# A change to a kernel

A Trainium2 kernel in Tile. Each change is traced through the code before it is run; then its result is given, and at the end why.

## The inputs

The reference program's inputs, by name, type and shape:

~~~text
x: float32 [4, 512, 256]
ctx_2048: float32 [4, 1024, 512]
mask_S_fk1: float32 [512]
mask_S_fk0: float32 [512]
L0_xattn_Wq: float32 [256, 1024]
L0_xattn_Wk: float32 [512, 1024]
L0_xattn_Wv: float32 [512, 1024]
L0_xattn_Wo: float32 [1024, 256]
L0_xattn_bo: float32 [256]
L0_xattn_token_indices_A: int32 [2]
L0_xattn_token_indices_B: int32 [2]
L1_xattn_wq: float32 [256, 256]
L1_xattn_wk: float32 [512, 64]
L1_xattn_wv: float32 [512, 64]
L1_xattn_wo: float32 [256, 256]
L1_xattn_norm_w: float32 [256]
L2_xattn_Wq: float32 [256, 1024]
L2_xattn_Wk: float32 [512, 1024]
L2_xattn_Wv: float32 [512, 1024]
L2_xattn_Wo: float32 [1024, 256]
L2_xattn_bo: float32 [256]
L2_xattn_token_indices_A: int32 [2]
L2_xattn_token_indices_B: int32 [2]
L3_xattn_Wq: float32 [256, 1024]
L3_xattn_Wk: float32 [512, 1024]
L3_xattn_Wv: float32 [512, 1024]
L3_xattn_Wo: float32 [1024, 256]
L3_xattn_bo: float32 [256]
L3_xattn_token_indices_A: int32 [2]
L3_xattn_token_indices_B: int32 [2]
~~~

## The kernel

This version passes the check below. Parts that the changes do not touch are left out, as marked.

~~~python
from contextlib import ExitStack
import concourse.bass as bass
import concourse.tile as tile
from concourse import mybir
from concourse.masks import make_identity
from concourse._compat import with_exitstack
FP = mybir.dt.float32
BF = mybir.dt.bfloat16
I32 = mybir.dt.int32
AF = mybir.ActivationFunctionType
ALU = mybir.AluOpType
AX = mybir.AxisListType
PSUM = bass.MemoryType.PSUM
P = 128
B, S, C = 4, 512, 256
T, CT = 1024, 512
NI = S // P
NT = T // P
KC = C // P
KT = CT // P
EPS = 1e-5
SUPPRESS = 20.0
class Group:
    def __init__(self, **kw):
        self.__dict__.update(kw)
        self.masked = self.l != 1
        self.w = {}
        self.rows = [slice(64 * j, 64 * (j + 1)) for j in range(2)]
        self.name = f"{self.l}_{self.b}_{self.u}"
def units(b):
    out = []
    for l in range(4):
        for u in range(8):
            out.append(
                Group(l=l, b=b, u=u, p=u, r=u // 2 ^ 1, h=u % 2, first=u == 0, last=u == 7)
            )
    return out
MASKED_TURNS = (
# ... lines 39 to 41 left out
GROUPED_TURNS = (
# ... lines 43 to 45 left out
CONTEXT_STEPS = ((1, 2, 3, 4), (5, 5, 6, 6), (7, 7, 8, 8))
def order():
    batches = [units(b) for b in range(B)]
    steps = []
    for turns in zip(MASKED_TURNS, GROUPED_TURNS):
        steps.append([None if s == "." else batches[int(s)].pop(0) for s in turns])
        assert all(g is None or g.masked == (n == 0) for n, g in enumerate(steps[-1]))
    assert not any(batches)
    return steps
@with_exitstack
def kernel_body(ctx: ExitStack, tc: tile.TileContext, a: dict, out: bass.AP):
    nc = tc.nc
    def pool(name, **kw):
        return ctx.enter_context(tc.tile_pool(name=name, bufs=1, **kw))
# ... lines 60 to 62 left out
    def t_(shape, tag, name, bufs=1, dtype=FP):
        return sb.tile(shape, dtype, tag=tag, name=name, bufs=bufs)
    ps_all = ps.tile([P, 8, S], FP, tag="ps", name="ps")
    given_back = dict.fromkeys(range(8), 0)
    returns = [0]
    tabled = [False]
    class Place:
        def __init__(self, width=2, last=2, among=(4, 5, 6, 7)):
            free = given_back
            if width == 2:
# ... lines 73 to 75 left out
                at = min(whole, key=lambda n: max(free[n], free[n + 1]))
            elif tabled[0] and any(n in free for n in among):
                at = min((n for n in among if n in free), key=lambda n: free[n])
            else:
                at = min(free, key=lambda n: free[n] + (2 if n ^ 1 in free else 0))
            self.banks = range(at, at + width)
            for n in self.banks:
                del free[n]
            self.ap = ps_all[:, at : at + width, :].rearrange("p n q -> p (n q)")
        def back(self, late=0):
            returns[0] += 1
            for n in self.banks:
                given_back[n] = returns[0] + late
    st_all = t_([P, 3, NT + 1, 2 * S], "st", "st")
    sets_free = [0, 1, 2]
    def st_slot(n):
        return st_all[:, n // (NT + 1), n % (NT + 1), :]
    def take_set(g):
        g.set = sets_free.pop(sets_free.index(min(sets_free)))
        g.st = [st_slot((NT + 1) * g.set + t) for t in range(NT)]
        g.mx = st_slot((NT + 1) * g.set + NT)
    def give_set(g):
        sets_free.append(g.set)
    ctx.enter_context(tc.manual_schedule())
    ident = t_([P, P], "ident", "ident")
    make_identity(nc, ident)
    ones = t_([P, P], "ones", "ones")
    nc.vector.memset(ones, 1.0)
    eps = t_([P, 1], "eps", "eps")
    nc.vector.memset(eps, EPS)
    def one_row(j):
        t = ident[:, j : j + 1]
        return t
    part = t_([P, 5], "part", "part")
    for n in range(3):
        nc.vector.tensor_tensor(part[:, n : n + 1], one_row(n), one_row(3 + n), ALU.add)
        nc.vector.tensor_tensor(part[:, n : n + 1], part[:, n : n + 1], one_row(64 + n), ALU.add)
        nc.vector.tensor_tensor(part[:, n : n + 1], part[:, n : n + 1], one_row(67 + n), ALU.add)
    for n in range(2):
        nc.vector.reduce_sum(part[:, 3 + n : 4 + n], ident[:, 3 * n : 3 * n + 3], axis=AX.X)
        rest = t_([P, 1], "rest", f"rest{n}")
        nc.vector.reduce_sum(rest, ident[:, 64 + 3 * n : 64 + 3 * n + 3], axis=AX.X)
        nc.vector.tensor_tensor(part[:, 3 + n : 4 + n], part[:, 3 + n : 4 + n], rest, ALU.add)
    aug_q = t_([P, S], "aug_q", "aug_q", dtype=BF)
    aug_k = {}
    MASKED = (0, 2, 3)
    NX = 4 * len(MASKED)
    FAR = 4.0 * T
    rank = t_([P, NX], "rank", "rank")
    key_rows = {}
    def order_keys():
        tok_i = t_([1, NX], "tok_i", "tok_i", dtype=I32)
        tok_f = t_([P, NX], "tok_f", "tok_f")
        for i, l in enumerate(MASKED):
            for j, n in enumerate("AB"):
                at = 4 * i + 2 * j
                (nc.sync, nc.scalar)[j].dma_start(
                    out=tok_i[:, at : at + 2],
                    in_=a[f"L{l}_xattn_token_indices_{n}"].rearrange("(o n) -> o n", o=1),
                )
        nc.vector.memset(tok_f, 0.0)
        nc.vector.tensor_copy(tok_f[0:1, :], tok_i)
        tok_place = Place(1)
        tok_all = tok_place.ap[:, 0:NX]
        nc.tensor.matmul(tok_all, lhsT=ones, rhs=tok_f, start=True, stop=True)
        def room(n, k=NX):
            return st_slot(17)[:, n * 256 : n * 256 + k]
        def square(n):
            return room(n, NX * NX).rearrange("p (j i) -> p j i", i=NX)
        def of_j(t):
            return t.rearrange("p (j o) -> p j o", o=1).to_broadcast([P, NX, NX])
        def of_i(t):
            return t.rearrange("p (o i) -> p o i", o=1).to_broadcast([P, NX, NX])
        tok, valid, first, far = (st_slot(17)[:, 768 + NX * n : 768 + NX * (n + 1)] for n in range(4))
        pos, key = t_([P, NT], "pos", "pos"), t_([P, NT], "key", "key")
        col, some = t_([P, 1], "col", "col"), t_([P, 4], "some", "some")
        before = square(0)
        nc.gpsimd.iota(
            before, pattern=[[1, NX], [-1, NX]], base=0, channel_multiplier=0,
            allow_small_or_imprecise_dtypes=True,
        )
        nc.gpsimd.iota(
            pos, pattern=[[P, NT]], base=0, channel_multiplier=1, allow_small_or_imprecise_dtypes=True
        )
        nc.vector.tensor_copy(tok, tok_all)
        tok_place.back()
        nc.vector.tensor_scalar(far, tok, 0.0, float(T), ALU.is_lt, ALU.mult)
        nc.vector.tensor_tensor(tok, tok, far, ALU.add)
        nc.vector.tensor_scalar(valid, tok, 0.0, None, ALU.is_ge)
        nc.vector.scalar_tensor_tensor(valid, tok, float(T), valid, ALU.is_lt, ALU.mult)
        same = square(1)
        nc.vector.tensor_tensor(same, of_j(tok), of_i(tok), ALU.is_equal)
        nc.vector.scalar_tensor_tensor(same, before, 0.5, same, ALU.is_gt, ALU.mult)
        nc.vector.tensor_reduce(first, same, AX.X, ALU.max)
        nc.vector.scalar_tensor_tensor(first, first, 0.5, valid, ALU.is_lt, ALU.mult)
        nc.vector.tensor_tensor(same, of_j(tok), of_i(tok), ALU.is_gt)
        nc.vector.tensor_tensor(same, same, of_i(first), ALU.mult)
        nc.vector.reduce_sum(rank, same, axis=AX.X)
        nc.vector.reduce_sum(some[:, 0:1], first, axis=AX.X)
        nc.vector.tensor_tensor(far, tok, rank, ALU.subtract)
        nc.vector.scalar_tensor_tensor(far, far, -FAR, first, ALU.add, ALU.mult)
        nc.vector.tensor_scalar(far, far, FAR, None, ALU.add)
# ... lines 178 to 199 left out
    def load_masks():
        def st_tile(name, shape, _n=[8]):
            _n[0] += 1
            return st_slot(_n[0])[:, 0 : shape[1]]
        m = st_tile("mask", (P, S))
        nc.vector.memset(m, 0.0)
        for j in range(2):
            for n, name in enumerate(("mask_S_fk1", "mask_S_fk0")):
                nc.sync.dma_start(
                    out=m[64 * j + 3 * n : 64 * j + 3 * n + 3, :], in_=a[name].partition_broadcast(3)
                )
        nc.vector.tensor_scalar(m, m, 1.0, SUPPRESS, ALU.subtract, ALU.mult)
        total = st_tile("mask_total", (P, S))
        nc.vector.memset(total, 0.0)
        for n in range(3):
            low = st_tile(f"mask_bf{n}", (P, S)).bitcast(BF)[:, 0:S]
            nc.vector.tensor_copy(low, m)
            wide = st_tile(f"mask_wide{n}", (P, S))
            nc.vector.tensor_copy(wide, low)
            nc.vector.scalar_tensor_tensor(
                total, wide, part[:, n : n + 1], total, ALU.mult, ALU.add
            )
            if n < 2:
                nc.vector.tensor_tensor(m, m, wide, ALU.subtract)
        nc.vector.tensor_copy(aug_q, total)
    def make_keys():
        key = st_slot(15)[:, 0:P]
        nc.gpsimd.iota(
            key, pattern=[[1, P]], base=0, channel_multiplier=0, allow_small_or_imprecise_dtypes=True
        )
        for i, l in enumerate(MASKED):
            at = []
            for j in range(2):
                t = st_slot(15 + i // 2)[:, (1 + 2 * (i % 2) + j) * P : (2 + 2 * (i % 2) + j) * P]
                one, two = (rank[:, 4 * i + 2 * j + n : 4 * i + 2 * j + n + 1] for n in range(2))
                nc.vector.tensor_scalar(t, key, one, None, ALU.is_equal)
                nc.vector.scalar_tensor_tensor(t, key, two, t, ALU.is_equal, ALU.max)
                at.append(t)
            nc.vector.scalar_tensor_tensor(at[0], at[1], 0.5, at[0], ALU.is_lt, ALU.mult)
            nc.vector.tensor_scalar(at[0], at[0], part[:, 3:4], None, ALU.mult)
            aug_k[l] = t_([P, P], f"aug_k{l}", f"aug_k{l}", dtype=BF)
            nc.vector.scalar_tensor_tensor(
                aug_k[l], at[1], part[:, 4:5], at[0], ALU.mult, ALU.add
            )
    columns = {}
    def load_column(name):
        t = t_([P, KC], "col" + name, "col" + name)
        nc.sync.dma_start(out=t, in_=a[name].rearrange("(k p) -> p k", p=P))
        columns[name] = t
    xs = {}
    ctx_kept = {
        b: dr.tile([P, KT, T], FP, tag=f"kept{b}", name=f"kept{b}", bufs=1) for b in range(B)
    }
    ctx_half, ctx_whole = {}, {}
    def new_half(b, n):
        ctx_half[b, n] = t_([P, KT, S], f"ctx{n}", f"ctx{n}_{b}")
    def fetch_half(b, n):
        new_half(b, n)
        nc.sync.dma_start(out=ctx_half[b, n], in_=ctx_kept[b][:, :, n * S : (n + 1) * S])
    def fetch_whole(b):
        at = sets_free.pop(sets_free.index(max(sets_free)))
        ctx_whole[b] = at, st_all[:, at, 0:KT, :]
        nc.sync.dma_start(out=ctx_whole[b][1], in_=ctx_kept[b])
    def drop_whole(b):
        sets_free.append(ctx_whole.pop(b)[0])
    x_all = t_([P, 4, KC, S], "x", "x")
    x_free, x_at = [0, 1, 2, 3], {}
    def new_state(l, b):
        x_at[l, b] = x_free.pop(0)
        xs[l, b] = x_all[:, x_at[l, b]]
        return xs[l, b]
    def drop_state(l, b):
        x_free.append(x_at[l, b])
    def load_parts(b, first):
        at_slot = [-1]
        def raw_tile(name, shape):
            if not first:
                return t_(list(shape), "stage", name)
            at_slot[0] += 1
            return st_slot(at_slot[0]).rearrange("p (i c) -> p i c", i=shape[1])
        def part_x():
            raw = raw_tile(f"xraw{b}", (P, NI, C))
            nc.sync.dma_start(out=raw, in_=a["x"][b].rearrange("(i p) c -> p i c", p=P))
            def rest():
                x = new_state(0, b)
                w = Place()
                m = w.ap
                for kc in range(KC):
                    for i in range(NI):
                        nc.tensor.transpose(
                            m[:, kc * S + i * P : kc * S + (i + 1) * P],
                            raw[:, i, kc * P : (kc + 1) * P], ident,
                        )
                return lambda: (nc.scalar.copy(x, m.rearrange("p (k q) -> p k q", q=S)), w.back())
            return rest
        def part_ctx(n):
# ... lines 296 to 301 left out
            for i in range(2):
                nc.gpsimd.indirect_dma_start(
                    out=raw[:, i, :], out_offset=None,
                    in_=a["ctx_2048"].rearrange("b t c -> (b t) c"),
                    in_offset=bass.IndirectOffsetOnAxis(
                        ap=key_rows[b][:, 2 * n + i : 2 * n + i + 1], axis=0
                    ),
                )
            def rest():
                w = Place()
                m = w.ap
                for k in range(KT):
                    for i in range(2):
                        nc.tensor.transpose(
                            m[:, (2 * k + i) * P : (2 * k + i + 1) * P],
                            raw[:, i, k * P : (k + 1) * P], ident,
                        )
                def evacuate():
                    if first:
                        if n % 2 == 0:
                            new_half(b, n // 2)
                        here = ctx_half[b, n // 2][:, :, n % 2 * 2 * P : (n % 2 + 1) * 2 * P]
                    else:
                        here = st_slot(19 + 2 * (n % 2)).rearrange("p (k q) -> p k q", k=KT)
                    nc.scalar.copy(here, m.rearrange("p (k q) -> p k q", q=2 * P))
                    w.back()
                    nc.sync.dma_start(
                        out=ctx_kept[b][:, :, 2 * n * P : 2 * (n + 1) * P], in_=here
                    )
# ... lines 331 to 333 left out
        return [part_x] + context if first else context + [part_x]
    def w_tile(g, n, kk, bufs):
        return t_([P, kk, P], f"w{n}", f"w{n}_{g.name}", bufs=bufs)
    def load_pair(n, q, halves=(slice(0, 2),), queue=nc.sync):
        g = masked[2 * q]
        w = t_([P, KT, 2 * P], f"w{n}", f"w{n}_{g.name}")
        for j, each in enumerate(masked[2 * q : 2 * q + 2]):
            each.w[n] = w[:, :, j * P : (j + 1) * P]
            each.w[n + "2"] = w
        def part(of):
            at = slice(of.start * P, of.stop * P)
            queue.dma_start(
                out=w[:, :, at],
                in_=a[f"L{g.l}_xattn_W{n}"][:, (g.p + of.start) * P : (g.p + of.stop) * P].rearrange(
                    "(k p) c -> p k c", p=P
                ),
            )
        return [lambda of=of: part(of) for of in halves]
    def load_grouped(g, n):
        if n == "k":
            w = t_([P, NT, P], "v1", f"wk_{g.name}")[:, 0 : KT // 2, :]
        else:
            room = t_([P, S], "o1", f"wv_{g.name}")
            w = room[:, 0 : S // 2]
            g.wqs = [t_([P, KC, P], "wq1", f"wq1_{g.name}")]
            g.wqs.append(room[:, S // 2 : S].rearrange("p (k c) -> p k c", c=P))
        w = w.rearrange("p k c -> p (k c)") if n == "k" else w
        g.w[n] = w.rearrange("p (k c) -> p k c", c=64)
        if n == "v":
            for i in range(2):
                for k in range(KC):
                    nc.sync.dma_start(
                        out=g.wqs[i][:, k, :].rearrange("p (g r) -> p g r", r=32),
                        in_=a["L1_xattn_wq"][k * P : (k + 1) * P, :].rearrange(
                            "p (g r) -> p g r", r=64
                        )[:, :, 32 * i : 32 * (i + 1)],
                    )
        nc.sync.dma_start(
            out=g.w[n], in_=a[f"L1_xattn_w{n}"].rearrange("(k p) c -> p k c", p=P)
        )
    def load_q(g):
        if g.masked:
            g.wq = w_tile(g, "q", KC, 2)
            nc.sync.dma_start(
                out=g.wq,
                in_=a[f"L{g.l}_xattn_Wq"][:, g.p * P : (g.p + 1) * P].rearrange("(k p) c -> p k c", p=P),
            )
    def load_o(g):
        if g.masked or g.u % 4 == 3:
            g.wo = t_([P, C], "wo", f"wo_{g.name}", bufs=4)
        if g.masked:
            nc.sync.dma_start(out=g.wo, in_=a[f"L{g.l}_xattn_Wo"][g.p * P : (g.p + 1) * P, :])
        elif g.u % 4 == 3:
            for i in range(4):
                at = 64 * i + 16 * g.r
                nc.sync.dma_start(out=g.wo[32 * i : 32 * (i + 1), :], in_=a["L1_xattn_wo"][at : at + 32, :])
    kts, qts = ([t_([P, S], f"{n}{h}", f"{n}{h}") for h in range(2)] for n in ("kt1", "qt1"))
    q_kept = [
        [dr.tile([S // 8, S], FP, tag=f"q{r}{h}", name=f"q{r}{h}", bufs=1) for h in range(2)]
        for r in range(4)
    ]
    o_kept = dr.tile([P, S], FP, tag="o_kept", name="o_kept", bufs=1)
    def clear_grouped():
        for h in range(2):
            nc.gpsimd.memset(kts[h], 0.0)
            nc.gpsimd.memset(qts[h], 0.0)
        for r in range(4):
            for h in range(2):
                nc.sync.dma_start(out=q_kept[r][h], in_=qts[h][0:64, :])
    def spare(b, n):
        at = (NT + 1) * ctx_whole[b][0] + KT + n // 2
        return st_slot(at)[:, n % 2 * S : (n % 2 + 1) * S]
    def fetch_queries(g):
        for h in range(2):
            for odd in range(2):
                nc.sync.dma_start(out=qts[h][64 * odd : 64 * (odd + 1), :], in_=q_kept[g.r][h])
    gq = {}
    def k_half(g, n):
        k_part(g, n, 0)
        return k_part(g, n, 1)
    def k_part(g, n, part):
        if not g.masked:
            return k_grouped(g, part)
        if n == 0 and part == 0:
            g.kt = t_([P, T], "kt", f"kt_{g.name}", bufs=2)
        if part == 0:
            g.k_place = Place(1)
        w = g.k_place
        m = w.ap
        for k in (2 * part, 2 * part + 1):
            nc.tensor.matmul(
                m, lhsT=g.w["k"][:, k, :], rhs=ctx_half[g.b, n][:, k, :],
                start=(k == 0), stop=(k == KT - 1),
            )
        if part:
            return lambda: (nc.scalar.copy(g.kt[:, n * 512 : (n + 1) * 512], m), w.back())
    def k_grouped(g, part):
        if part == 0:
            g.k_place = Place(1)
        w = g.k_place
        m = w.ap
        for k in (2 * part, 2 * part + 1):
            for odd in range(2):
                nc.tensor.matmul(
                    m[64 * odd : 64 * (odd + 1), :], lhsT=g.w["k"][:, k, :],
                    rhs=ctx_whole[g.b][1][:, k, :].rearrange("p (i e q) -> p e i q", e=2, q=P)[:, odd],
                    start=(k == 0), stop=(k == KT - 1),
                )
        def evacuate():
            here = spare(g.b, 0)
            nc.scalar.copy(here, m)
            w.back()
            for h in range(2):
                for odd in range(2):
                    for j in range(2):
                        there = 64 * odd + 32 * j
                        at = 64 * odd + 16 * (2 * h + j)
                        nc.sync.dma_start(out=kts[h][there : there + 16, :], in_=here[at : at + 16, :])
        if part:
            return evacuate
    def v_pair(g, n, half):
        if n == 0 and half == 0:
            pair_v = t_([P, NT, 2 * P], "v", f"v_{g.name}")
            for j in range(2):
                masked[g.n + j].v = pair_v[:, :, j * P : (j + 1) * P]
            g.v2 = pair_v
        if half == 0:
            g.v_place = Place(1)
        w = g.v_place
        m = w.ap
        t = 2 * n + half
        for k in range(KT):
            nc.tensor.matmul(
                m[:, half * 2 * P : (half + 1) * 2 * P],
                lhsT=ctx_half[g.b, t // 4][:, k, t % 4 * P : (t % 4 + 1) * P], rhs=g.w["v2"][:, k, :],
                start=(k == 0), stop=(k == KT - 1),
            )
        if half:
            return lambda: (
                nc.scalar.copy(
                    g.v2[:, 2 * n : 2 * n + 2, :], m.rearrange("p (t q) -> p t q", q=2 * P)
                ),
                w.back(),
            )
    early = [True]
    def small(n, shape):
        if early[0] and n == 5:
            return t_([P, KC, S], "xn", f"first{len(turns)}_{len(early)}")
        at = (22 if early[0] else 18) + n
        return st_slot(at).rearrange("p (i c) -> p i c", c=shape)
    def parts_of_context(b):
        a11, a12 = (ctx_half[b, 0][:, 2 * j : 2 * j + 2, :] for j in range(2))
        a21, a22 = (ctx_half[b, 1][:, 2 * j : 2 * j + 2, :] for j in range(2))
        return a11, a12, a21, a22, *(small(n, S) for n in range(4))
    def combine_context(b):
        a11, a12, a21, a22, s1, s2, s3, s4 = parts_of_context(b)
        for out_, x, y, op in (
            (s1, a21, a22, ALU.add), (s2, s1, a11, ALU.subtract),
            (s3, a11, a21, ALU.subtract), (s4, a12, s2, ALU.subtract),
        ):
            nc.gpsimd.tensor_tensor(out_, x, y, op)
    def parts_of_weights(w):
        b11, b12 = (w[:, 0:2, j * P : (j + 1) * P] for j in range(2))
        b21, b22 = (w[:, 2:4, j * P : (j + 1) * P] for j in range(2))
        t = small(4, P)
        return b11, b12, b21, b22, *(t[:, 2 * n : 2 * n + 2, :] for n in range(4))
    def combine_weights(w):
        b11, b12, b21, b22, t1, t2, t3, t4 = parts_of_weights(w)
        for out_, x, y in ((t1, b12, b11), (t2, b22, t1), (t3, b22, b12), (t4, b21, t2)):
            nc.gpsimd.tensor_tensor(out_, x, y, ALU.subtract)
    def seven_products(b, w, is_keys, out_of):
        a11, a12, _, a22, s1, s2, s3, s4 = parts_of_context(b)
        b11, _, b21, b22, t1, t2, t3, t4 = parts_of_weights(w)
        both = small(5, S)
        first, fifth = both[:, 0, :], both[:, 1, :]
        at = {}
        def product(place, left_, right, opens=False, ends=False):
            if opens:
                at[place] = Place(1)
            m = at[place].ap
            n = 0
            for t in range(1 if is_keys else NI):
                q = slice(t * P, (t + 1) * P)
                for k in range(2):
                    nc.tensor.matmul(
                        m if is_keys else m[:, q],
                        lhsT=right[:, k, :] if is_keys else left_[:, k, q],
                        rhs=left_[:, k, :] if is_keys else right[:, k, :],
                        start=opens and n == 0, stop=ends and k == 1 and t == (0 if is_keys else NI - 1),
                        skip_group_check=True,
                    )
                    n += 1
            return m
        def like(t):
            return t if is_keys else t.rearrange("p (t q) -> p t q", q=P)
        def one():
            m = product("a", a11, b11, True)
            return lambda: nc.scalar.copy(first, m)
        def five():
            m = product("e", s1, t1, True)
            return lambda: nc.scalar.copy(fifth, m)
        def six():
            m = product("a", s2, t2)
            return lambda: nc.scalar.copy(at["e"].ap, m)
        def two():
            m = product("f", a12, b21, True, True)
            return lambda: (
                nc.vector.tensor_tensor(out_of(0, 0), like(m), like(first), ALU.add),
                at["f"].back(),
            )
        def seven():
            m = product("a", s3, t3)
            return lambda: nc.scalar.copy(out_of(1, 1), like(m))
        def add_fifth(i):
            nc.gpsimd.tensor_tensor(out_of(i, 1), out_of(i, 1), like(fifth), ALU.add)
        def three():
            m = product("e", s4, b22, ends=True)
            return lambda: (nc.scalar.copy(out_of(0, 1), like(m)), at["e"].back(), add_fifth(0))
        def four():
            m = product("a", a22, t4, ends=True)
            return lambda: (nc.scalar.copy(out_of(1, 0), like(m)), at["a"].back(), add_fifth(1))
        return [(1.75, each) for each in (one, five, six, two, seven, three, four)]
    def fast_keys(one, two):
        def out_of(half, unit):
            if not hasattr(one, "kt"):
                for g in (one, two):
                    g.kt = t_([P, T], "kt", f"kt_{g.name}", bufs=2)
            return (one, two)[unit].kt[:, half * S : (half + 1) * S]
        return seven_products(one.b, one.w["k2"], True, out_of)
    def fast_values(g):
        def out_of(half, unit):
            if not hasattr(g, "v2"):
                pair_v = t_([P, NT, 2 * P], "v", f"v_{g.name}")
                for j in range(2):
                    masked[g.n + j].v = pair_v[:, :, j * P : (j + 1) * P]
                g.v2 = pair_v
            return g.v2[:, NI * half : NI * (half + 1), unit * P : (unit + 1) * P]
        return seven_products(g.b, g.w["v2"], False, out_of)
    def clear_values(g):
        g.v = t_([P, NT, P], "v1", f"v_{g.name}")
        nc.gpsimd.memset(g.v, 0.0)
    def v_quarter(g, n):
        if n == 0:
            g.v_place = Place(1)
        w = g.v_place
        m = w.ap
        for t in range(2 * n, 2 * n + 2):
            for k in range(KT):
                nc.tensor.matmul(
                    m[:, t * 64 : (t + 1) * 64],
                    lhsT=ctx_whole[g.b][1][:, k, t * P : (t + 1) * P], rhs=g.w["v"][:, k, :],
                    start=(k == 0), stop=(k == KT - 1),
                )
        def evacuate():
            v = g.v.rearrange("p t (g d) -> p t g d", d=32)
            nc.scalar.copy(v[:, :, :, 0:16], m.rearrange("p (t g d) -> p t g d", g=4, d=16))
            w.back()
            nc.scalar.copy(
                v[:, :, :, 16:17], ones[:, 0:32].rearrange("p (t g o) -> p t g o", t=8, o=1)
            )
        if n == 3:
            return evacuate
    def project_q(g):
        g.qt = t_([P, S], "qt", f"qt_{g.name}", bufs=2)
        x = xs[g.l, g.b]
        w = Place(1)
        m = w.ap
        for k in range(KC):
            nc.tensor.matmul(m, lhsT=g.wq[:, k, :], rhs=x[:, k, :], start=(k == 0), stop=(k == KC - 1))
        if g.last:
            drop_state(g.l, g.b)
        def evacuate():
            nc.scalar.mul(g.qt, m, 0.125)
            w.back()
        return evacuate
    def grouped_q(g, i):
        x = gq[g.b, "xn"]
        w = Place(1)
        m = w.ap
        for k in range(KC):
            nc.tensor.matmul(m, lhsT=g.wqs[i][:, k, :], rhs=x[:, k, :], start=(k == 0), stop=(k == KC - 1))
        def evacuate():
            here = spare(g.b, 2 + i)
            nc.scalar.mul(here, m, 0.25)
            w.back()
            for r in range(2):
                for n in range(4):
                    at = 32 * n + 16 * r
                    nc.sync.dma_start(
                        out=q_kept[2 * i + r][n // 2][32 * (n % 2) : 32 * (n % 2) + 16, :],
                        in_=here[at : at + 16, :],
                    )
            if i == 0:
                fetch_queries(g)
        return evacuate
    def reciprocal_rows(out_, in_, room):
        turned = room[:, 0:S]
        short = t_([P, S // 32, 1], "short", f"short{len(turns)}")
        turns.append(0)
        nc.vector.transpose(turned, in_)
        nc.vector.reciprocal(short, turned.rearrange("p (c r) -> p c r", r=32)[:, :, 0:1])
        nc.vector.transpose(
            out_.rearrange("p (c r) -> p c r", r=32), short.to_broadcast([P, S // 32, 32])
        )
    turns = []
    def norm_square(b):
        gq[b, "xn"] = t_([P, KC, S], "xn", f"xn{b}")
        nc.scalar.activation(gq[b, "xn"], xs[1, b], AF.Square)
    def rms_norm(b, room):
        x, xn, nw = xs[1, b], gq[b, "xn"], columns["L1_xattn_norm_w"]
        w = Place(1)
        m = w.ap
        for k in range(KC):
            nc.tensor.matmul(m, lhsT=ones, rhs=xn[:, k, :], start=(k == 0), stop=(k == KC - 1))
        def evacuate():
            inv = t_([P, S], "stage", f"inv{b}")
            nc.scalar.activation(inv, m, AF.Sqrt, bias=eps, scale=1.0 / C)
            w.back()
            reciprocal_rows(inv, inv, room)
            for k in range(KC):
                nc.vector.scalar_tensor_tensor(
                    xn[:, k, :], x[:, k, :], nw[:, k : k + 1], inv, ALU.mult, ALU.mult
                )
        return evacuate
    def logits_pair(g, i):
        ws = [Place(), Place()]
        for odd in range(2):
            for j in range(2):
                rows = slice(64 * odd + 32 * j, 64 * odd + 32 * (j + 1))
                nc.tensor.matmul(
                    ws[odd].ap[:, j * S : (j + 1) * S], lhsT=g.kt[rows, i * P : (i + 1) * P],
                    rhs=g.qt[rows, :], start=True, stop=True,
                )
        for odd, w in enumerate(ws):
            t = 2 * i + odd
            nc.scalar.copy(g.st[t], w.ap)
            if tabled[0]:
                w.back()
                block_max(g, t)
            elif t == 0:
                g.mx_place = w
            else:
                w.back()
                top = g.mx_place.ap
                nc.vector.tensor_tensor(top, top, g.st[t], ALU.max)
    def scores(g):
        take_set(g)
        if not tabled[0]:
            g.mx_place = Place()
        for t in range(NT):
            w = g.mx_place if t == 0 and not tabled[0] else Place(last=4)
            m = w.ap
            keys = slice(t * P, (t + 1) * P)
            for j in range(2):
                nc.tensor.matmul(
                    m[:, j * S : (j + 1) * S], lhsT=g.kt[g.rows[j], keys], rhs=g.qt[g.rows[j], :],
                    start=True, stop=t > 0,
                )
            if t == 0:
                for j in range(2):
                    nc.tensor.matmul(
                        m[:, j * S : (j + 1) * S], lhsT=aug_k[g.l][g.rows[j], keys],
                        rhs=aug_q[g.rows[j], :], start=False, stop=True,
                    )
            nc.scalar.copy(g.st[t], m)
            if tabled[0]:
                w.back()
                block_max(g, t)
            elif t:
                w.back()
                top = g.mx_place.ap
                nc.vector.tensor_tensor(top, top, g.st[t], ALU.max)
    def place_out(g, width=1):
        g.place = Place(width)
        g.po, g.psum = g.place.ap[:, 0:S], g.place.ap[:, S:]
    def attend(g, blocks=range(NT)):
        for t in blocks:
# ... lines 711 to 722 left out
    def keep_even(g):
        if g.h == 0:
            gq[g.b, "o"] = t_([P, S], "o1", f"o1_{g.name}")
        nc.scalar.copy(gq[g.b, "o"][64 * g.h : 64 * (g.h + 1), :], g.po[0:64, :])
    def keep_odd(g):
        half = gq[g.b, "o"][64 * g.h : 64 * (g.h + 1), :]
        nc.vector.tensor_tensor(half, half, g.po[64:128, :], ALU.add)
        if g.h == 0:
            g.place.back()
    tops = t_([P, NT, 32], "tops", "tops")
    def over_quarter(out_, of, op):
        nc.vector.tensor_reduce(
            out_, of.rearrange("p (b x) -> p b x", x=32), AX.X, op, apply_transpose=True
        )
    def block_max(g, t):
        over_quarter(tops[:, t, :], g.st[t], ALU.max)
# ... lines 739 to 763 left out
    def max_everywhere(g):
        if not g.masked:
            g.mb = g.mx
        else:
            if not tabled[0]:
                g.mb_place = Place()
            g.mb = g.mb_place.ap
        nc.vector.transpose(
            g.mb.rearrange("p (b r) -> p b r", r=32), g.every.to_broadcast([P, 2 * S // 32, 32])
        )
    def subtract(g, t):
        if not g.masked:
            nc.gpsimd.tensor_tensor(g.st[t], g.st[t], g.mb, ALU.subtract)
            return
        nc.vector.tensor_tensor(g.st[t], g.st[t], g.mb, ALU.subtract)
        if t == NT - 1:
            g.mb_place.back()
    def exponentials(g, t):
        st = g.st[t]
        nc.scalar.activation(st, st, AF.Exp)
        if t == 0 or not g.masked:
            return
        g.acc = g.mx
        if t < g.now:
            running_sum(g, t)
    def sums(g):
        for j in range(2):
            nc.tensor.matmul(
                g.psum[g.rows[j], :], lhsT=ones[:, 0:64], rhs=g.acc[:, j * S : (j + 1) * S],
                start=True, stop=True,
            )
        g.ot = t_([P, S], "ot", f"ot_{g.name}", bufs=3)
# ... lines 796 to 798 left out
        def add(n):
            for j in range(2):
                nc.tensor.matmul(
                    g.psum[g.rows[j], :], lhsT=ones[:, 0:64], rhs=parts_of[n][:, j * S : (j + 1) * S],
                    start=(n == 0), stop=(n == NT - g.now),
                )
# ... lines 805 to 814 left out
    def running_sum(g, t):
        nc.gpsimd.tensor_tensor(g.acc, g.st[0] if t == 1 else g.acc, g.st[t], ALU.add)
    def turn_grouped(g):
        normalise_grouped(g, g.place.ap)
        g.place.back()
# ... lines 820 to 856 left out
    def normalise(g):
        reciprocal_sums(g)
        scale_out(g)
    def sums_beside(g):
        w = Place(1, among=range(8))
        m = w.ap
        for j in range(2):
            nc.tensor.matmul(
                m[g.rows[j], :], lhsT=ones[:, 0:64], rhs=g.acc[:, j * S : (j + 1) * S],
                start=True, stop=True,
            )
        def turned():
            g.ot = t_([P, S], "ot", f"ot_{g.name}", bufs=3)
            reciprocal_rows(g.ot, m, g.ot)
            w.back()
            scale_out(g)
        return turned
    def scale_out(g):
        nc.vector.tensor_tensor(g.ot, g.po, g.ot, ALU.mult)
        g.place.back()
    def project_out(*of):
        g = of[0]
        x, acc = xs[g.l, g.b], xs.get((g.l + 1, g.b))
        opens = acc is None
        if opens and g.masked:
            acc = new_state(g.l + 1, g.b)
        elif opens:
            acc = xs[g.l + 1, g.b] = x
            x_at[g.l + 1, g.b] = x_at[g.l, g.b]
        w = Place()
        m = w.ap
        for k in range(KC):
            for each in of:
                nc.tensor.matmul(
                    m[:, k * S : (k + 1) * S], lhsT=each.wo[:, k * P : (k + 1) * P], rhs=each.ot,
                    start=each is g, stop=each is of[-1],
                )
        y = m.rearrange("p (k q) -> p k q", q=S)
        def add_last(q):
            nc.vector.tensor_tensor(acc[:, :, q], y[:, :, q], acc[:, :, q], ALU.add)
        def add():
            if g is masked[-1]:
                for i in range(0, NI, 2):
                    add_last(slice(i * P, (i + 2) * P))
                    store(g.b, range(i, i + 2))
                left[g.b] = -1
            elif opens and g.masked:
                bo = columns[f"L{g.l}_xattn_bo"]
                for k in range(KC):
# ... lines 906 to 908 left out
            else:
                nc.vector.tensor_tensor(acc, y, x if opens else acc, ALU.add)
            w.back()
        left[g.b] -= len(of)
        return add
    def store(b, blocks=range(NI)):
        x = xs[4, b]
        o = t_([P, NI, C], "stage", f"out{b}_{blocks[0]}")
        w = Place()
        m = w.ap
        for n, i in enumerate(blocks):
            for k in range(KC):
                nc.tensor.transpose(
                    m[:, n * C + k * P : n * C + (k + 1) * P], x[:, k, i * P : (i + 1) * P], ident
                )
        count = len(blocks)
        (nc.vector.tensor_copy if blocks[0] else nc.scalar.copy)(
            o[:, 0:count, :], m[:, 0 : count * C].rearrange("p (i c) -> p i c", c=C)
        )
        if blocks[-1] == NI - 1:
            drop_state(4, b)
        w.back()
        nc.sync.dma_start(
            out=out[b].rearrange("(i p) c -> p i c", p=P)[:, blocks[0] : blocks[-1] + 1, :],
            in_=o[:, 0:count, :],
        )
    steps = order()
    masked = [g for g, _ in steps if g]
    step_of = {(g.l, g.b, g.u): n for n, both in enumerate(steps) for g in both if g}
    for n, g in enumerate(masked):
        g.n, g.ring = n, n % 2
    def at(n):
        return steps[n] if 0 <= n < len(steps) else (None, None)
    def masked_at(n):
        return masked[n] if n < len(masked) else None
    def with_next(g):
        other = masked_at(g.n + 1)
        return other and other is not masked[-1] and (other.l, other.b) == (g.l, g.b)
    def head(g):
        return steps[step_of[1, g.b, 0]][1]
    def share(g):
        g.kt, g.qt = kts[g.h], qts[g.h]
    parts = {}
    for b in range(B):
        first = next(g for g in masked if (g.b, g.l, g.u) == (b, 0, 0))
        for n, part_of in enumerate(load_parts(b, first.n == 0)):
            at_step = -1
            if first.n:
                before = masked[first.n - 2]
                at_step = step_of[before.l, before.b, before.u] - 1
                if n < 4:
                    at_step = CONTEXT_STEPS[b - 1][n]
            parts.setdefault(at_step, []).append(part_of)
    def run(items):
        for _, w in items:
            done = w()
            if callable(done):
                done()
    order_keys()
    rests = [p() for p in parts[-1]]
    g0, g1 = masked[0:2]
    of_k = load_pair("k", 0, (slice(0, 1), slice(1, 2)))
    of_k[0]()
    load_q(g0)
    of_k[1]()
    load_masks()
    make_keys()
    rests[1:1] = [lambda: project_q(g0)]
    rests[4:4] = [lambda: k_half(g0, 0), lambda: load_pair("v", 0, queue=nc.scalar)[0]]
    for w in rests + [lambda: k_half(g0, 1)]:
        w()()
    load_q(g1)
    for l in (0, 2, 3):
        load_column(f"L{l}_xattn_bo")
    load_column("L1_xattn_norm_w")
    clear_grouped()
    def keys(*of):
        return [
            (1.7, lambda h=h, part=part, each=each: k_part(each, h, part))
            for h in range(2 if of[0].masked else 1) for each in of for part in range(2)
        ]
    def values(of):
        if of.masked:
            return [(1.8, lambda n=n, h=h: v_pair(of, n, h)) for n in range(NI) for h in range(2)]
        return [(1.4, lambda n=n: v_quarter(of, n)) for n in range(4)]
    def idle_set(n):
        if n < 10:
            return 0 < n
        return n < len(steps) - 2 and not (
            at(n)[1] or at(n + 1)[1] or at(n + 2)[1] and at(n + 2)[1].first
        )
    combined_of = None
    attended = None
    ready = []
    held = []
    left = {b: 32 - 6 for b in range(B)}
    kept_of = 0
    for n in range(len(steps) + 2):
        g, lam = at(n)
        follows, coming = at(n + 1)
        tabled[0] = bool(lam and coming)
        soon = at(n + 2)[1]
        g1, attended = attended, g
        ending = n >= len(steps) - 2
        rests = [p() for p in parts.get(n, ())] if n >= 0 else []
        kk = []
        if g:
            kk = masked[1:2] if n == 0 else masked[g.n + 1 : g.n + 3] if g.n % 2 else []
        def load_masked():
            nonlocal kept_of
            if g and masked_at(g.n + 2):
                if g.n % 2 == 0:
                    load_pair("k", g.n // 2 + 1)[0]()
                elif g.n > 0:
                    load_pair("v", g.n // 2 + 1)[0]()
                load_q(masked_at(g.n + 2))
            if g1:
                load_o(g1)
            if kk and kk[0].b != kept_of:
                kept_of = kk[0].b
                for h in range(2):
                    fetch_half(kept_of, h)
        def load_others():
            third = at(n + 3)[1]
            if third and third.first:
                load_grouped(third, "k")
            if soon and soon.first:
                load_grouped(soon, "v")
            if coming:
                load_o(coming)
        if n > 0:
            load_masked()
        early[0] = n < 10
        fast_k = n > 0 and bool(kk) and idle_set(n)
        fast_v = bool(g) and g.n % 2 == 0 and idle_set(n)
        if fast_k or fast_v:
            assert 2 in sets_free, n
            combine_weights(kk[0].w["k2"] if fast_k else g.w["v2"])
            fresh = combined_of != (kk[0] if fast_k else g).b
            if fresh:
                combined_of = (kk[0] if fast_k else g).b
                combine_context(combined_of)
        else:
            combined_of = None
        if soon and soon.first:
            fetch_whole(soon.b)
        outs = []
        for each in ready:
            if each.masked and each.u % 2 == 0 and with_next(each):
                held.append(each)
            else:
                outs.append(held + [each] if each.masked else [each])
                if each.masked:
                    held = []
        ready = []
# ... lines 1064 to 1066 left out
        def pass_events(us):
            while events and events[0][0] < us:
                events.pop(0)[2]()
        def behind_exponentials():
            pass_events(99.0)
            while late:
                late.pop(0)()
        def pair(i):
            if i == 0:
                behind_exponentials()
                take_set(coming)
            logits_pair(coming, i)
            if i == NT // 2 - 1:
                max_quarters(coming)
                max_everywhere(coming)
        if coming:
            share(coming)
            if coming.first:
                clear_values(coming)
            elif coming.h == 0:
                fetch_queries(coming)
        by_ones = tabled[0]
# ... lines 1089 to 1091 left out
        if g:
            g.now = NT if masked_at(g.n + 1) else 4
            scores(g)
        if g1 and g:
# ... lines 1096 to 1098 left out
                exponentials(lam, t)
        if g:
            max_quarters(g)
            max_everywhere(g)
        if g1 and g:
            attend(g1)
            give_set(g1)
            if not ending and not by_ones:
                late.append(lambda: normalise(g1))
        elif g1:
            attend_last(g1)
            adds = [project_out(*each) for each in outs]
            outs = []
            reciprocal_rows(g1.ot, g1.psum, g1.mx)
            scale_out(g1)
            for add in adds:
                add()
        if g:
            for t in range(NT):
                events.append((0.7 + 1.2 * t, g, lambda t=t: subtract(g, t)))
                events.append((3.3 + 1.22 * t, g, lambda t=t: exponentials(g, t)))
            if lam:
                for t in range(4, NT):
                    events.append((2.0 * t - 7.5, lam, lambda t=t: exponentials(lam, t)))
            events.sort(key=lambda e: e[0])
        if coming:
            pairs += [((18.0 if coming.first else 12.0) + 2.5 * i, i) for i in range(NT // 2)]
        fill, of_grouped = (
            [
                (1.8 * len(each), lambda each=each: project_out(*each))
                for each in outs if each[0].masked == m
            ]
            for m in (True, False)
        )
        outs = []
        of_queries = []
        if follows and not (follows.l and follows.u == 0):
            of_queries.append((1.7, lambda: project_q(follows)))
        if coming and coming.first:
            of_queries += [(1.7, lambda i=i: grouped_q(coming, i)) for i in range(2)]
        if fast_k:
            of_keys = fast_keys(*kk)
            if fresh:
                of_keys[1:4] = of_keys[3:4] + of_keys[1:3]
            fill = of_keys[:2] + fill + of_keys[2:4] + of_queries + of_keys[4:]
        elif fast_v:
            of_values = fast_values(g)
            if fresh:
                of_values[1:4] = of_values[3:4] + of_values[1:3]
            fill = of_values[:2] + fill + of_queries + of_values[2:]
        else:
            fill += of_queries
            if kk:
                fill += keys(*kk)
        of_values = values(g) if g and g.n % 2 == 0 and not fast_v else []
        before = 2 if by_ones else 4
        fill += of_values[:before] + of_grouped + of_values[before:]
        if lam:
            def attend_grouped():
                while any(of is lam for _, of, _ in events):
                    events.pop(0)[2]()
                lam.v = head(lam).v
                place_out(lam)
                attend(lam)
                give_set(lam)
                late.append(lambda: keep_odd(lam))
                if lam.h == 1:
                    late.append(lambda: turn_grouped(lam))
                return lambda: keep_even(lam)
            total, where = 0.0, 0
            while where < len(fill) and total < (8.0 if by_ones and of_values else 9.5):
                total += fill[where][0]
                where += 1
# ... lines 1172 to 1174 left out
        if soon and soon.first:
            def square():
                behind_exponentials()
                norm_square(soon.b)
# ... lines 1179 to 1181 left out
            fill.append((1.7, lambda: rms_norm(soon.b, room)))
        fill += [(1.0, rest) for rest in rests]
        if coming and coming.first:
            fill += values(coming)
            fill.append((0.0, lambda: drop_whole(coming.b)))
        if follows and follows.l and follows.u == 0:
            fill[-1:-1] = [(1.7, lambda: project_q(follows))]
        if g1 and g and ending:
            def by_products():
                sums(g1)
                return lambda: late.append(
                    lambda: (reciprocal_rows(g1.ot, g1.psum, g1.mx), scale_out(g1))
                )
# ... lines 1195 to 1209 left out
        if lam and lam.u % 4 == 3:
            ready.append(lam)
        if g1 and g1 not in ready:
            ready.append(g1)
        if n == 0:
# ... lines 1215 to 1220 left out
def kernel(**inputs):
# ... lines 1222 to 1228 left out
    for name, value in inputs.items():
        v = _np.ascontiguousarray(value)
        arrays[f"in_{name}_dram"] = v
        args[name] = nc.dram_tensor(
            f"in_{name}_dram", v.shape, _mybir.dt.from_np(v.dtype), kind="ExternalInput"
        ).ap()
    out = nc.dram_tensor("out_0_dram", (B, S, C), _mybir.dt.float32, kind="ExternalOutput").ap()
    with _tile.TileContext(nc) as tc:
# ... lines 1237 to 1240 left out
~~~

## The check

Each version is built for the chip and then run in the instruction-level simulator with its race detector on. The run must end, and the outputs must be finite and agree with the reference within bounds. A version can fail by a data race, a semaphore race, a deadlock, NaN or inf, wrong values, a read of memory that it has not written, or a refusal by the build. The simulator fills memory that was never written with NaN and refuses most reads of bytes that still belong to an earlier tile. Tile gives a tile its slot at its first write; tiles of one tag take their slots in the order in which the code first writes them, while other ready work may be reordered; a deadlock over slots is found when the kernel is built.

## Change 1, to the kernel above

~~~diff
--- before.py
+++ after.py
@@ -123,6 +123,11 @@
     FAR = 4.0 * T
     rank = t_([P, NX], "rank", "rank")
     key_rows = {}
+    def keep_busy(count):
+        w = Place(1)
+        for _ in range(count):
+            nc.tensor.matmul(w.ap[:, 0:P], lhsT=ones, rhs=ones, start=True, stop=True)
+        w.back()
     def order_keys():
         tok_i = t_([1, NX], "tok_i", "tok_i", dtype=I32)
         tok_f = t_([P, NX], "tok_f", "tok_f")
@@ -137,7 +142,9 @@
         nc.vector.tensor_copy(tok_f[0:1, :], tok_i)
         tok_place = Place(1)
         tok_all = tok_place.ap[:, 0:NX]
+        keep_busy(6)
         nc.tensor.matmul(tok_all, lhsT=ones, rhs=tok_f, start=True, stop=True)
+        keep_busy(7)
         def room(n, k=NX):
             return st_slot(17)[:, n * 256 : n * 256 + k]
         def square(n):
@@ -371,13 +378,19 @@
         nc.sync.dma_start(
             out=g.w[n], in_=a[f"L1_xattn_w{n}"].rearrange("(k p) c -> p k c", p=P)
         )
+    first_queries = range(2, 6)
     def load_q(g):
-        if g.masked:
+        if g.n in first_queries:
+            at = 2 * P * (g.n - 2)
+            g.wq = x_all[:, 3].rearrange("p k q -> p (k q)")[:, at : at + 2 * P].rearrange(
+                "p (k c) -> p k c", c=P
+            )
+        else:
             g.wq = w_tile(g, "q", KC, 2)
-            nc.sync.dma_start(
-                out=g.wq,
-                in_=a[f"L{g.l}_xattn_Wq"][:, g.p * P : (g.p + 1) * P].rearrange("(k p) c -> p k c", p=P),
-            )
+        nc.sync.dma_start(
+            out=g.wq,
+            in_=a[f"L{g.l}_xattn_Wq"][:, g.p * P : (g.p + 1) * P].rearrange("(k p) c -> p k c", p=P),
+        )
     def load_o(g):
         if g.masked or g.u % 4 == 3:
             g.wo = t_([P, C], "wo", f"wo_{g.name}", bufs=4)
@@ -594,7 +607,10 @@
         if n == 3:
             return evacuate
     def project_q(g):
-        g.qt = t_([P, S], "qt", f"qt_{g.name}", bufs=2)
+        if g.n in first_queries:
+            g.qt = x_all[:, g.n // 2, g.n % 2, :]
+        else:
+            g.qt = t_([P, S], "qt", f"qt_{g.name}", bufs=2)
         x = xs[g.l, g.b]
         w = Place(1)
         m = w.ap
@@ -967,15 +983,23 @@
     order_keys()
     rests = [p() for p in parts[-1]]
     g0, g1 = masked[0:2]
-    of_k = load_pair("k", 0, (slice(0, 1), slice(1, 2)))
-    of_k[0]()
-    load_q(g0)
-    of_k[1]()
+    of_first = [g0] + [masked[n] for n in first_queries]
+    for each in of_first:
+        load_q(each)
+    load_pair("v", 0)[0]()
+    for of_k in load_pair("k", 0, (slice(0, 1), slice(1, 2))):
+        of_k()
     load_masks()
     make_keys()
-    rests[1:1] = [lambda: project_q(g0)]
-    rests[4:4] = [lambda: k_half(g0, 0), lambda: load_pair("v", 0, queue=nc.scalar)[0]]
-    for w in rests + [lambda: k_half(g0, 1)]:
+    def two_tiles(n):
+        v_pair(g0, n, 0)
+        return v_pair(g0, n, 1)
+    x_part, *c_parts = rests
+    for w in [
+        x_part, *(lambda each=each: project_q(each) for each in of_first),
+        c_parts[0], lambda: two_tiles(0), c_parts[1], c_parts[2], lambda: k_half(g0, 0),
+        c_parts[3], lambda: two_tiles(1), lambda: k_half(g0, 1),
+    ]:
         w()()
     load_q(g1)
     for l in (0, 2, 3):
@@ -989,7 +1013,8 @@
         ]
     def values(of):
         if of.masked:
-            return [(1.8, lambda n=n, h=h: v_pair(of, n, h)) for n in range(NI) for h in range(2)]
+            opened = 0 if of.n else 2
+            return [(1.8, lambda n=n, h=h: v_pair(of, n, h)) for n in range(opened, NI) for h in range(2)]
         return [(1.4, lambda n=n: v_quarter(of, n)) for n in range(4)]
     def idle_set(n):
         if n < 10:
@@ -1021,7 +1046,8 @@
                     load_pair("k", g.n // 2 + 1)[0]()
                 elif g.n > 0:
                     load_pair("v", g.n // 2 + 1)[0]()
-                load_q(masked_at(g.n + 2))
+                if g.n + 2 not in first_queries:
+                    load_q(masked_at(g.n + 2))
             if g1:
                 load_o(g1)
             if kk and kk[0].b != kept_of:
@@ -1132,7 +1158,7 @@
         )
         outs = []
         of_queries = []
-        if follows and not (follows.l and follows.u == 0):
+        if follows and follows.n not in first_queries and not (follows.l and follows.u == 0):
             of_queries.append((1.7, lambda: project_q(follows)))
         if coming and coming.first:
             of_queries += [(1.7, lambda i=i: grouped_q(coming, i)) for i in range(2)]
~~~

### Trace

1. The hunks, in order.
- Hunk 1 adds `keep_busy`: one `Place(1)` bank, matmuls of `ones` by `ones` into columns 0:128, then `w.back()`.
- Hunk 2 calls `keep_busy(6)` before and `keep_busy(7)` after the `tok_all` matmul.
- Hunk 3: `load_q` drops the `g.masked` test; for `g.n` in 2..5, `g.wq` is a view of `x_all[:, 3]`.
- Hunk 4: `project_q` puts `g.qt` of units 2..5 in `x_all[:, g.n // 2, g.n % 2, :]`.
- Hunk 5: the prologue loads five `wq`, moves `load_pair("v", 0)` to the sync queue, projects five queries, adds `two_tiles(0)` and `two_tiles(1)`, and moves `k_half(g0, 0)` behind `c_parts[2]`.
- Hunk 6: `values` starts at `n = 2` for `of.n == 0`.
- Hunks 7 and 8 skip `load_q` and `project_q` for units 2..5 in the loop.

2. Does `keep_busy` touch the bank of `tok_all`? `tok_place = Place(1)` runs first. With all banks free every key is 0 + 2, so `min` gives bank 0, and `del free[n]` removes it. In `keep_busy(6)` bank 1 has key 0 because its partner is taken, so it is chosen. `back()` sets `given_back[1] = 1`; in `keep_busy(7)` bank 1 has key 1 against 2 for the others. The Trainium skill, page PSUM — Partial Sum Buffer, says a `first_mm` matmul clears bits only in the bank of its output, so bank 0 is untouched. Both operands are `ones`, written by `nc.vector.memset(ones, 1.0)`, and 128 fp32 columns fit a bank. Nothing reads the result.

3. Does `load_q` meet a group without `n`? Its callers pass `masked[n]`, `g0`, `g1` and `masked_at(g.n + 2)`. `for n, g in enumerate(masked): g.n, g.ring = ...` runs before the prologue. `project_q(follows)` receives the masked member of a step, and `values` reads `of.n` only under `if of.masked`. Every use has the attribute.

4. The views of `x_all`, shape `[P, 4, KC, S]`. Slot 3 flattens to 1024 columns. `at` is 0, 256, 512, 768 for units 2, 3, 4, 5, each 256 wide, and the last ends at 1024. The shape `[P, 2, 128]` equals that of `w_tile(g, "q", KC, 2)`. The queries land at `[1, 0]`, `[1, 1]`, `[2, 0]`, `[2, 1]`, each `[P, 512]`. These regions are disjoint from each other and from slot 0, which `new_state(0, b)` pops first.

5. Is `x = xs[g.l, g.b]` defined for units 2..5 in the prologue? Only `xs[0, 0]` exists after `x_part`. The turn tables are left out. The first entry of `CONTEXT_STEPS` puts batch 1's context at steps 1 to 4, and its x part comes one step before `masked[first.n - 2]`. A batch 1 unit therefore cannot start before about step 5, and `kept_of = 0` with `kk` taken in pairs points to batch 0 for the early units. Whether `masked[2..5]` are all layer 0, batch 0 is not printed; the printed lines are consistent with it.

6. Does `new_state` hand out slot 1, 2 or 3 while a query still lives there? `x_free` is `[1, 2, 3]` after the prologue, and the change does not reserve them.
- The first `project_out` of layer 0 runs `acc = new_state(g.l + 1, g.b)` and pops slot 1, which holds the queries of units 2 and 3.
- Taking one masked unit a step: at step 0 `attended` becomes `masked[0]`. At step 1 `g1 = masked[0]` is appended to `ready`.
- At step 2 it has `u % 2 == 0` and `with_next`, so it goes to `held`; `masked[1]` joins `ready`.
- At step 3 `outs` gets `[masked[0], masked[1]]`. `scores(g)` for `masked[3]` is emitted first and reads `x_all[:, 1, 1, :]`. `project_out` sits in `fill`, which is built after it.
- `g.qt` of a masked unit is read only in `scores` among the printed lines, so the write of slot 1 follows its last reader in program order. Tile orders the write after that read through the access history of the tile `x`.

7. Slot 2, and the x part of batch 1. That part's `rest` also calls `new_state(0, b)`; `fill += [(1.0, rest) for rest in rests]` places it late in the step.
- Unit 5 reads `x_all[:, 2, 1, :]` in `scores` at step 5, so a pop of slot 2 is harmless from the fill of step 5 on.
- The step is `step_of[before] - 1` with `before = masked[first.n - 2]`, which is about `first.n - 3`. For `first.n = 8` this is step 5, after `scores` of unit 5.
- For `first.n` of 6 or 7 the pop would come at step 3 or 4 and overwrite a query before it is read.
- The parts of batch 1 have their context at steps 1, 2, 3, 4, with `context + [part_x]` putting x last. Batch 2's context begins at step 5. This fits x at step 5 or later, but the table that decides it is left out.
- Slot 3 is last read in the prologue projections, before any pop.

8. Do the tags deadlock? Tag `wq` has two slots and is now taken by `g0`, `g1`, then unit 6 at step 4; fewer tiles than before. Tag `qt` is taken by `g0` in the prologue, `g1` at step 0 and unit 6 at step 5. Tag `wv` has one slot: at the top of a step `load_masked` runs only for `n > 0`, and the call for step 0 sits in left-out lines. The prologue tile is written once by the default `halves`, columns 0:256, covering both units.

9. Are the inputs of `two_tiles` written first? `c_parts[0]` evacuates part 0 with `new_half(b, 0)` and writes columns 0:256 of `ctx_half[0, 0]`. `two_tiles(0)` has `t = 0, 1` and reads `t % 4 * P` up to column 256, exactly those bytes. `two_tiles(1)` has `t = 2, 3`, columns 256:512, written by `c_parts[1]` earlier. `k_half(g0, 0)` follows parts 0 and 1, and `k_half(g0, 1)` follows parts 2 and 3. `g.w["v2"]` is set by `load_pair("v", 0)`. Each list entry returns a callable, so `w()()` holds.

10. Is `v` covered once? `v_pair(g0, 0, 0)` allocates `pair_v`, and the evacuations write `g.v2[:, 0:2]` and `[:, 2:4]`. At step 0 `idle_set(0)` gives `0 < 0`, false, so `fast_v` is false and `values(g)` runs `n = 2, 3`, writing blocks 4:8. The list shrinks from 8 to 4 items, and the slices `[:before]` and `[before:]` still partition it. Each half opens with `start=(k == 0)` after the other half's group has ended, so no open sum loses its bits.

11. PSUM banks in the prologue: each entry takes a place and gives it back in its own evacuation, so at most two banks are held. The pair selection in `__init__` is left out.

12. Forecast. No printed line shows a certain fault. The riskiest new access is the use of slots 1 and 2 of `x_all` for early queries while `x_free` still lists them. Slot 1 is closed by `held.append(each)`, which delays the first `project_out` to the fill of step 3, behind `scores`. Slot 2 depends on the unprinted turn table, and the context steps suggest step 5 or later; wrong values would follow otherwise. The version is expected to pass.

Verdict before the run: it passes the check (chance of passing: 77 in 100).

### Result

The version passed the check. It also gave the right result on a Trainium2 chip.

## Why change 1 passed

A near version read memory that it had not written, or went out of bounds:

~~~text
RuntimeError: Attempt to read data for sbuf tensor x_100 (id: 15) accessed memory that's uninitialized
~~~

From that version to this one:

~~~diff
--- before.py
+++ after.py
@@ -386,10 +386,10 @@
                 "p (k c) -> p k c", c=P
             )
-        elif g.masked:
+        else:
             g.wq = w_tile(g, "q", KC, 2)
-            nc.sync.dma_start(
-                out=g.wq,
-                in_=a[f"L{g.l}_xattn_Wq"][:, g.p * P : (g.p + 1) * P].rearrange("(k p) c -> p k c", p=P),
-            )
+        nc.sync.dma_start(
+            out=g.wq,
+            in_=a[f"L{g.l}_xattn_Wq"][:, g.p * P : (g.p + 1) * P].rearrange("(k p) c -> p k c", p=P),
+        )
     def load_o(g):
         if g.masked or g.u % 4 == 3:
~~~

The new views into tile `x` are the weak point. For `g.n in first_queries` (units 2 to 5), `g.wq` is a 256-column piece of `x_all[:, 3]`, at 0, 256, 512 and 768. `x_free` starts as `[0, 1, 2, 3]` and the prologue pops only slot 0, so no state is in slot 3 when `project_q` reads `lhsT=g.wq[:, k, :]`. The only writer is `nc.sync.dma_start(out=g.wq, ...)`, which stands after the `if`/`else` and so runs for both branches.

In the near version that DMA is indented under `elif g.masked:`. Units 2 to 5 take the `if` branch, get the view and no load. The message reports an uninitialized read of sbuf tensor `x_100`. It names no instruction; the reader is likely the first matmul of `project_q` for `masked[2]`. The rule comes from the message: here the bytes of `g.wq` must be written before the matmul reads them. The near version on a chip is not run.

The unchanged kernel was safe with the DMA under `if g.masked:` because allocation and load shared that one branch. The queries in slots 1 and 2 are written by `nc.scalar.mul(g.qt, m, 0.125)` before `scores` reads them. With one masked unit a step, which the left-out turn tables decide, `held.append(each)` delays the first `project_out`, with its `new_state`, until after unit 3's `scores`.

The trace in hindsight. The forecast was right. Steps 6 and 7, on the reuse of slots 1 and 2, decided it. The trace missed the line that the near version breaks: step 4 checked the offsets of the slot 3 views but never named the `dma_start` that writes them, and step 12 ranked only the slot reuse. Steps 5, 6 and 7 rested on the unprinted turn tables, step 8 guessed at the load of step 0, and steps 9 and 11 rested on the left-out return of `part_ctx` and the pair selection. The pass, in the simulator and on the chip, settles the doubts of steps 5 and 7: no query was overwritten before its read.

To carry over. When a change adds a branch that points an operand at a view of an existing tile, check by indentation that the load still runs on that branch, and name the instruction that writes those bytes before the first read. Where the view borrows slots that a free list still offers, find the first pop and confirm that it follows the last reader.
